# A change to a kernel

A Trainium2 kernel in raw Bass. Each change is traced through the code before it is run; then its result is given, and at the end why.

## The inputs

From the reference program:

~~~python
kernel_name = 'mk_hybrid_d1_jaxref_r8_07c625'
~~~

The reference program's inputs, by name, type and shape:

~~~text
L0_attn_a_x: float32 [16, 256, 128]
L0_attn_a_wq: float32 [128, 128]
L0_attn_a_wk: float32 [128, 128]
L0_attn_a_wv: float32 [128, 128]
L0_attn_b_w_q: float32 [16, 64, 128]
L0_attn_b_w_k: float32 [16, 64, 128]
L0_attn_b_w_v: float32 [16, 64, 128]
L0_attn_b_w_o: float32 [1024, 128]
L0_ffn_W1: float32 [8, 128, 512]
L0_ffn_b1: float32 [8, 512]
L0_ffn_W2: float32 [8, 512, 128]
L0_ffn_b2: float32 [8, 128]
L0_ffn_Wr: float32 [128, 8]
L0_ffn_br: float32 [8]
~~~

## The kernel

This version passes the check below. Parts that the changes do not touch are left out, as marked.

~~~python
from contextlib import ExitStack
import numpy as np
import concourse.bass as bass
from concourse import mybir
F32 = mybir.dt.float32
F32R = mybir.dt.float32r
BF16 = mybir.dt.bfloat16
I32 = mybir.dt.int32
ALU = mybir.AluOpType
ACT = mybir.ActivationFunctionType
AX = mybir.AxisListType
P = 128
NB, M, D = 16, 256, 128
TPB = M // P
NT = NB * TPB
H, DK = 16, 64
NPAIR = H // 2
E, F = 8, 512
FC = F // P
GROUPS = 2
GB = NB // GROUPS
GT = GB * TPB
NJ = GT + E - 1
NL = GROUPS * NJ
W1W = F + FC
W2W = FC * D + D
RING = 4
EPS = 1e-5
SCALE_A = float(1.0 / np.sqrt(np.float32(D)))
SCALE_B = float(1.0 / np.sqrt(np.float32(DK)))
MASKED, LOWEST = -3.0e38, -3.4e38
YCHUNKS = ((0, 6), (6, 12), (12, 18), (18, NJ))
XCHUNKS = ((0, 4), (4, NJ))
C_ID, C_UP, C_ONE = 0, P, 2 * P
C_ZERO, C_MASK = 3 * P, 4 * P
C_E8 = 5 * P
C_SCAN = C_E8 + E
C_TILE = C_SCAN + E * GT
C_W = C_TILE + NJ * E
def one_pass(ap):
    return ap.bitcast(F32R)
def ds(i, n=1):
    return bass.ds(i, n)
def fixed(v):
    return isinstance(v, int)
def wait(eng, sem, value):
    if not fixed(value) or value > 0:
        eng.wait_ge(sem, value)
def turns(eng, body, first, last, n=2):
    assert first % n == 0 and last % n == 0
    with eng.Fori(first // n, last // n) as turn:
        for u in range(n):
            body(turn * n + u, u)
def peeled(body, first, last, n=2):
    for s in range(first, last):
        body(s, s % n)
def expert_steps(eng, step):
    second = NJ // RING * RING
    peeled(step, 0, 2 * RING, RING)
    turns(eng, step, 2 * RING, second, RING)
    peeled(step, second, second + RING, RING)
    turns(eng, step, second + RING, NL // RING * RING, RING)
    peeled(step, NL // RING * RING, NL + 5, RING)
def has(b, n=NB):
    return not fixed(b) or 0 <= b < n
def build(nc, x, wqk_a, wv_a, rope, w_q, w_k, wv_b, w_o, W1, b1t, W2, b2, Wr, br, cst, out):
    ctx = ExitStack()
    with ctx:
        def sb(name, shape, dt=F32):
            return ctx.enter_context(nc.sbuf_tensor(name, shape, dt))
        def sem(name):
            return ctx.enter_context(nc.semaphore(name))
        xs_dram = [nc.dram_tensor(f"xs_dram{g}", [P * NJ, D], F32, kind="Internal").ap() for g in range(GROUPS)]
        ys_dram = [nc.dram_tensor(f"ys_dram{g}", [P * NJ, D], F32, kind="Internal").ap() for g in range(GROUPS)]
        X = sb("X", [P, NT, D])
        CST = sb("CST", [P, C_W])
# ... lines 77 to 80 left out
        WQK = sb("WQK", [P, 4, D])
        WVA = sb("WVA", [P, D])
        ROPE = sb("ROPE", [P, 2, 2 * M])
        QKh, QKl = (sb(n, [P, H, D]) for n in ("QKh", "QKl"))
        WVBh, WVBl = (sb(n, [P, H * DK]) for n in ("WVBh", "WVBl"))
        WO = sb("WO", [P, NPAIR, D])
        W1S = sb("W1S", [P, E, W1W])
        W2S = sb("W2S", [P, E, W2W])
        WRS = sb("WRS", [P, E])
        BRS = sb("BRS", [P, E])
        LN = {}
        for n in "AFB":
            LN[n] = {
                "stats": sb(f"stats{n}", [P, 2, TPB, 6]), "mv": sb(f"mv{n}", [P, 2, TPB, 2]),
                "var": sb(f"var{n}", [P, 2, TPB]), "rstd": sb(f"rstd{n}", [P, 2, TPB]),
                "out": sb(f"ln{n}", [P, 2, TPB, D]),
                "s_stats": sem(f"ln{n}_stats"), "s_mv": sem(f"ln{n}_mv"), "s_var": sem(f"ln{n}_var"),
                "s_rstd": sem(f"ln{n}_rstd"), "s_out": sem(f"ln{n}_out"),
            }
        xnT = sb("xnT", [P, 2, M])
        qks = sb("qks", [P, 2 * M])
        va = sb("va", [P, 2, TPB, D])
        mxa, nba, rsa, ria = (sb(n, [P, 2, TPB]) for n in ("mxa", "nba", "rsa", "ria"))
        xh, xl = (sb(n, [P, 2, M]) for n in ("xh", "xl"))
        gT = sb("gT", [P, 2, M])
        mxb, nbb, rsb, rib = (sb(n, [P, 4, TPB]) for n in ("mxb", "nbb", "rsb", "rib"))
        pb = sb("pb", [P, 4, 3 * P])
        pTb = sb("pTb", [P, 2, 3 * P])
        vb = sb("vb", [P, 2, TPB, H * DK])
        rot = vb[:, 0, 0, :].rearrange("p (a m) -> p a m", a=2)
        qk = vb[:, 0, 1, :].rearrange("p (a b m) -> p a b m", a=2, b=2)
        pa = vb[:, 1, 0, :].rearrange("p (a b m) -> p a b m", a=2, b=TPB)
        pTa = vb[:, 1, 1, :].rearrange("p (a b m) -> p a b m", a=2, b=TPB)
        yT = sb("yT", [P, 2, NPAIR, M])
        WQB = yT[0:DK, 0, :, :].rearrange("p a (c d) -> p (a c) d", c=2)
        WKB = yT[0:DK, 1, :, :].rearrange("p a (c d) -> p (a c) d", c=2)
        WVB = pb.rearrange("p a b -> p (a b)")[:, 0:H * DK]
        yflat = yT.rearrange("p a b m -> p (a b m)")
        w2b2 = yflat[:, 0:RING * W2W].rearrange("p (r w) -> p r w", r=RING)
        hT = yflat[:, RING * W2W:RING * W2W + 2 * F].rearrange("p (a c t) -> p a c t", a=2, c=FC)
        TOK = sb("TOK", [P, NT, D])
        fT = sb("fT", [P, 2, M])
        LG = sb("LG", [P, NT, E])
        GATE = sb("GATE", [P, NT])
        POS = sb("POS", [P, NT], I32)
        TE = sb("TE", [P, NL], I32)
        r_mx = sb("r_mx", [P, GT])
# ... lines 128 to 141 left out
        r_pos = sb("r_pos", [P, GT])
        r_posi = sb("r_posi", [P, GT], I32)
        r_tile = sb("r_tile", [P, GT], I32)
        r_tilef = sb("r_tilef", [P, GT])
        r_cmp = sb("r_cmp", [P, NJ, E])
        r_te = sb("r_te", [P, NJ])
        XY = sb("XY", [P, NL, D])
        xs1 = sb("xs1", [P, 2, D])
        w1b1 = sb("w1b1", [P, 2, W1W])
        xsT = sb("xsT", [P, 2, P])
        PS = ctx.enter_context(nc.psum_tensor("PS", [P, 8, 512], F32))
        s_cst, s_x0, s_x1, s_wa, s_wb, s_wr, s_w1, s_w2, s_xs0 = (
            sem(n) for n in ("cst_in", "x_first_in", "x_rest_in", "w_attn_a_in", "w_attn_b_in", "w_router_in",
                             "w1_in", "w2_in", "xs_zeroed"))
        s_castb, s_zero = sem("consts_cast"), sem("zeros_set")
# ... lines 157 to 164 left out
        last_gathered = [sem(f"last_gathered{q}") for q in range(4)]
        xs_in = [[sem(f"xs_in{k}_{c}") for c in range(len(XCHUNKS))] for k in range(4)]
        ys_out = [sem(f"ys_out{k}") for k in range(4)]
        f_in, f_xT_ps, f_xT, f_w, f_h_ps, f_gelu, f_y_ps, f_y = (
            sem("f_" + n) for n in ("in", "xT_ps", "xT", "w", "h_ps", "gelu", "y_ps", "y"))
        b_qk_ps, b_qk, b_qkl, b_wv = (sem(n) for n in ("b_qk_ps", "b_qk", "b_qkl", "b_wv"))
        b_comb, b_xT_ps, b_xT, b_xl, b_v_ps, b_v, b_out_ps, b_x = (
            sem("b_" + n) for n in ("comb", "xT_ps", "xT", "xl", "v_ps", "v", "out_ps", "x"))
        b_g_ps, b_g, b_s_ps, b_max, b_nb, b_exp, b_rinv, b_p, b_pT_ps, b_pT, b_av, b_y = (
            sem("b_h" + n) for n in ("g_ps", "g", "s_ps", "max", "nb", "exp", "rinv", "p", "pT_ps", "pT", "av", "y"))
        dve_waited, pool_waited = sem("dve_waited"), sem("pool_waited")
        x_done, s_out = sem("x_done"), sem("out_stored")
        block = ctx.enter_context(nc.Block())
        @block.sync
        def _(sp):
            xv = x.rearrange("b (t p) d -> p (b t) d", p=P)
            sp.dma_start(CST[:, :], cst).then_inc(s_cst, 16)
            sp.dma_start(X[:, 0:4, :], xv[:, 0:4, :]).then_inc(s_x0, 16)
            sp.dma_start(WQK[:, :, :], wqk_a).then_inc(s_wa, 16)
            sp.dma_start(ROPE[:, :, :], rope).then_inc(s_wa, 16)
            sp.dma_start(WVA[:, :], wv_a).then_inc(s_wa, 16)
            sp.dma_start(WRS[:, :], Wr).then_inc(s_wr, 16)
            sp.dma_start(BRS[:, :], br.rearrange("(a e) -> a e", a=1).to_broadcast([P, E])).then_inc(s_wr, 16)
            sp.dma_start(X[:, 4:NT, :], xv[:, 4:NT, :]).then_inc(s_x1, 16)
            sp.wait_ge(s_zero, 1)
            for g in range(GROUPS):
                sp.dma_start(xs_dram[g].rearrange("(p j) d -> p j d", p=P), XY[:, g * NJ:(g + 1) * NJ, :]).then_inc(s_xs0, 16)
            sp.dma_start(W1S[:, :, 0:F], W1.rearrange("e d f -> d e f")).then_inc(s_w1, 16)
            sp.dma_start(W1S[:, :, F:W1W], b1t).then_inc(s_w1, 16)
            for c in range(FC):
                sp.dma_start(W2S[:, :, c * D:(c + 1) * D],
                             W2[:, c * P:(c + 1) * P, :].rearrange("e p d -> p e d")).then_inc(s_w2, 16)
            sp.dma_start(W2S[:, :, FC * D:W2W], b2.rearrange("(a e) d -> a e d", a=1).to_broadcast([P, E, D])
                         ).then_inc(s_w2, 16)
            sp.dma_start(WQB, w_q.rearrange("h k c -> k h c")).then_inc(s_wb, 16)
            sp.dma_start(WKB, w_k.rearrange("h k c -> k h c")).then_inc(s_wb, 16)
            sp.dma_start(WVB, wv_b).then_inc(s_wb, 16)
            sp.dma_start(WO[:, :, :], w_o.rearrange("(a p) d -> p a d", p=P)).then_inc(s_wb, 16)
            for k in range(4):
                g = k % GROUPS
                xsv = xs_dram[g].rearrange("(p j) d -> p j d", p=P)
                ysv = ys_dram[g].rearrange("(p j) d -> p j d", p=P)
                sp.wait_ge(scattered[k], 16 * GT)
                if k >= GROUPS:
                    sp.wait_ge(gathered[k - GROUPS], 16 * GT)
                for c, (j0, j1) in enumerate(XCHUNKS):
                    sp.dma_start(XY[:, g * NJ + j0:g * NJ + j1, :], xsv[:, j0:j1, :]).then_inc(xs_in[k][c], 16)
                if k % 2 == 1:
                    for kk in (k - 1, k):
                        gg = kk % GROUPS
                        yv = ys_dram[gg].rearrange("(p j) d -> p j d", p=P)
                        for j0, j1 in YCHUNKS:
                            sp.wait_ge(f_y, NJ * kk + j1)
                            sp.dma_start(yv[:, j0:j1, :], XY[:, gg * NJ + j0:gg * NJ + j1, :]).then_inc(ys_out[kk], 16)
            ov = out.rearrange("b (t p) d -> p (b t) d", p=P)
            for q in range(8):
                sp.wait_ge(x_done, q + 1)
                sp.dma_start(ov[:, 4 * q:4 * q + 4, :], X[:, 4 * q:4 * q + 4, :]).then_inc(s_out, 16)
            sp.wait_ge(s_out, 8 * 16)
        @block.gpsimd
        def _(pool):
            nc.gpsimd.memset(XY[:, :, :], 0.0).then_inc(s_zero, 1)
            pool.wait_ge(s_castb, 1)
            def rstd(ln, n, slot):
                pool.wait_ge(ln["s_var"], n + 1)
                nc.gpsimd.tensor_tensor(ln["rstd"][:, slot, :], ln["var"][:, slot, :], half[:, :],
                                        ALU.pow).then_inc(ln["s_rstd"], 1)
            def scatter(k, t):
                tile = GT * (k % GROUPS) + t
                nc.gpsimd.indirect_dma_start(
                    out=xs_dram[k % GROUPS], out_offset=bass.IndirectOffsetOnAxis(ap=POS[:, tile:tile + 1], axis=0),
                    in_=TOK[:, tile, :], in_offset=None).then_inc(scattered[k], 16)
            def before_scatters(k):
                pool.wait_ge(r_step, STEPS * (k + 1))
                pool.wait_ge(r_tok, GB * (k + 1))
                if k < GROUPS:
                    pool.wait_ge(s_xs0, 32)
                else:
                    for c in range(len(XCHUNKS)):
                        pool.wait_ge(xs_in[k - GROUPS][c], 16)
            def gather(k, t):
                tile = GT * (k % GROUPS) + t
                nc.gpsimd.indirect_dma_start(
                    out=TOK[:, tile, :], out_offset=None, in_=ys_dram[k % GROUPS],
                    in_offset=bass.IndirectOffsetOnAxis(ap=POS[:, tile:tile + 1], axis=0)
                ).then_inc(gathered[k] if k < 3 else last_gathered[t // 4], 16)
            def attn_a(s, u):
                if has(s):
                    rstd(LN["A"], s, u)
                if has(s - 4):
                    rstd(LN["F"], s - 4, u)
                b = s - 1
                if has(b):
                    pool.wait_ge(a_qks, b + 1)
                    wait(pool, a_rope, b)
                    if fixed(b) and b == 0:
                        pool.wait_ge(s_wa, 48)
                    nc.gpsimd.tensor_tensor(rot[:, 1, :], qks[:, :], ROPE[:, 1, :], ALU.mult).then_inc(a_sin, 1)
            peeled(attn_a, 0, 8)
            turns(pool, attn_a, 8, 14)
# ... lines 265 to 293 left out
            def gather1(h):
                if h == 0:
                    pool.wait_ge(ys_out[1], 16 * len(YCHUNKS))
                gather(1, h)
            def scatter2(h):
                if h == 0:
                    before_scatters(2)
                scatter(2, h)
# ... lines 302 to 317 left out
        def _(act):
            def router_copies(n, tile, slot, bank):
                act.wait_ge(LN["F"]["s_out"], n + 1)
                nc.scalar.copy(TOK[:, ds(tile, TPB), :], LN["F"]["out"][:, slot, :, :]).then_inc(r_tok, 1)
                act.wait_ge(r_xT_ps, n + 1)
                wait(act, r_lg_ps, n - 1)
                nc.scalar.copy(fT[:, slot, :], PS[:, bank, 0:M]).then_inc(r_xT, 1)
            def attn_a(s, u):
# ... lines 326 to 355 left out
                if has(b):
                    act.wait_ge(a_v_ps, b + 1)
                    wait(act, a_out_ps, b - 1)
                    nc.scalar.copy(va[:, v, :, :], PS[:, 5, 0:TPB * D].rearrange("p (t d) -> p t d", t=TPB)).then_inc(a_v, 1)
            def route(k):
                act.wait_ge(r_step, STEPS * k + SHIFT_STEP)
                nc.scalar.activation(r_ex[:, :, :], r_sh[:, :, :], ACT.Exp).then_inc(r_exp, 1)
            def experts(layer):
                n0 = NL * layer
                def ring(j):
                    return n0 if fixed(j) and j < 2 else n0 + (j - 1)
                def step(s, u):
                    w, v = u % 2, (u + 1) % 2
                    j = s - 2
                    if has(j, NL):
                        act.wait_ge(f_xT_ps, n0 + (j + 1))
                        wait(act, f_h_ps, ring(j))
                        nc.scalar.copy(xsT[:, w, :], PS[:, 2 + w, 0:P]).then_inc(f_xT, 1)
                    j = s - 3
                    if has(j, NL):
                        act.wait_ge(f_h_ps, n0 + (j + 1))
                        wait(act, f_y_ps, ring(j))
                        for c in range(FC):
                            last = nc.scalar.activation(hT[:, v, c, :], PS[:, v, c * P:(c + 1) * P], ACT.Gelu,
                                                        bias=w1b1[:, v, F + c:F + c + 1])
                        last.then_inc(f_gelu, 1)
                expert_steps(act, step)
            def attn_b(s, u):
                hb, fb, v = s - 1, s - 2, (u + 1) % 2
                for h in range(H):
                    if has(hb):
                        cnt = hb * H + h
                        act.wait_ge(b_g_ps, cnt + 1)
                        wait(act, b_s_ps, cnt - 1)
                        nc.scalar.copy(gT[:, h % 2, :], PS[:, 4 + h % 2, 0:M]).then_inc(b_g, 1)
                        if h < 4:
                            act.wait_ge(b_v_ps, hb * 4 + (h + 1))
                            if h == 0:
                                wait(act, b_av, (hb - 1) * H)
                            nc.scalar.copy(vb[:, v, h % 2, (h // 2) * 512:(h // 2) * 512 + 512],
                                           PS[:, 6, :]).then_inc(b_v, 1)
                    b, hh = (hb, h - 1) if h >= 1 else (fb, H - 1)
                    if has(b):
                        cnt = b * H + hh
                        act.wait_ge(b_nb, cnt + 1)
                        wait(act, b_pT_ps, cnt - 3)
                        wait(act, b_rinv, cnt - 3)
                        r = hh % 4
                        nc.scalar.activation(pb[:, r, 0:P], PS[:, hh % 2, 0:P], ACT.Exp, bias=nbb[:, r, 0:1],
                                             scale=SCALE_B, accum_out=rsb[:, r, 0:1])
                        nc.scalar.activation(pb[:, r, P:3 * P], PS[:, hh % 2, P:3 * P], ACT.Exp, bias=nbb[:, r, 1:2],
                                             scale=SCALE_B, accum_out=rsb[:, r, 1:2]).then_inc(b_exp, 1)
                    if h == 10 and has(fb):
                        router_copies(fb + NB, TPB * fb, u, 6)
                    if h == 13 and has(s):
                        act.wait_ge(b_xT_ps, s + 1)
                        wait(act, b_s_ps, (s - 1) * H)
                        nc.scalar.copy(one_pass(xh[:, u, :]), PS[:, 6, 0:M])
                        nc.scalar.copy(xnT[:, u, :], PS[:, 6, 0:M]).then_inc(b_xT, 1)
            peeled(attn_a, 0, 8)
            turns(act, attn_a, 8, 14)
# ... lines 417 to 421 left out
                act.wait_ge(b_qk_ps, q + 1)
                nc.scalar.copy(one_pass(QKh[:, 4 * q:4 * q + 4, :]),
                               PS[:, q, :].rearrange("p (h d) -> p h d", h=4)).then_inc(b_qk, 1)
            act.wait_ge(s_wb, 64)
            nc.scalar.copy(one_pass(WVBh[:, :]), WVB).then_inc(b_wv, 1)
            experts(0)
            peeled(attn_b, 0, 4)
            turns(act, attn_b, 4, 10)
            route(2)
            turns(act, attn_b, 10, 16)
            peeled(attn_b, 16, 18)
            route(3)
            experts(1)
        @block.vector
        def _(dve):
# ... lines 437 to 439 left out
            nc.vector.memset(half[:, :], -0.5).then_inc(s_castb, 1)
            def norm_stats(ln, n, tile, slot):
                dve.sem_inc(dve_waited)
                for i in range(TPB):
                    last = nc.vector.bn_stats(ln["stats"][:, slot, i, :], X[:, ds(tile + i), :])
                last.then_inc(ln["s_stats"], 1)
                dve.wait_ge(ln["s_stats"], n + 1)
                dve.sem_inc(dve_waited)
                for i in range(TPB):
                    last = nc.vector.bn_aggr(ln["mv"][:, slot, i, :], ln["stats"][:, slot, i, :])
                last.then_inc(ln["s_mv"], 1)
                dve.wait_ge(ln["s_mv"], n + 1)
                nc.vector.tensor_scalar(ln["var"][:, slot, :], ln["mv"][:, slot, :, 1], EPS, None,
                                        ALU.add).then_inc(ln["s_var"], 1)
            def norm_apply(ln, n, tile, slot):
                dve.wait_ge(ln["s_rstd"], n + 1)
                for i in range(TPB):
                    last = nc.vector.tensor_scalar(ln["out"][:, slot, i, :], X[:, ds(tile + i), :],
                                                   ln["mv"][:, slot, i, 0:1], ln["rstd"][:, slot, i:i + 1],
                                                   ALU.subtract, ALU.mult)
                last.then_inc(ln["s_out"], 1)
            def logits(n, tile, bank):
                dve.wait_ge(r_lg_ps, n + 1)
                nc.vector.tensor_tensor(LG[:, ds(tile, TPB), :],
                                        PS[:, bank, M:M + TPB * E].rearrange("p (t e) -> p t e", t=TPB),
                                        BRS[:, None, :].to_broadcast([P, TPB, E]), ALU.add).then_inc(r_lg, 1)
            def attn_a(s, u):
                v = (u + 1) % 2
# ... lines 468 to 529 left out
                def then(ins):
                    done[0] += 1
                    ins.then_inc(r_step, 1)
                    dve.wait_ge(r_step, done[0])
                def over_e(ap):
                    return ap.unsqueeze(2).to_broadcast([P, GT, E])
# ... lines 536 to 583 left out
            def experts(layer):
                n0 = NL * layer
                def ring(j):
                    return n0 if fixed(j) and j < 2 else n0 + (j - 1)
                def step(s, u):
                    v, w, r = (u + 1) % 2, u % 2, u % RING
                    if has(s - 2, NL):
                        e = dve.value_load(TE[0:1, ds(s - 2)], min_val=0, max_val=E - 1)
                    j = s - 5
                    if has(j, NL):
                        n = n0 + j
                        dve.wait_ge(f_y_ps, n + 1)
                        nc.vector.tensor_tensor(XY[:, ds(j), :], PS[:, 4 + v, 0:D],
                                                w2b2[:, (u - 5) % RING, FC * D:W2W], ALU.add).then_inc(f_y, 1)
                    j = s - 2
                    if has(j, NL):
                        n = n0 + j
                        if fixed(j) and j == 0 and layer == 0:
                            dve.wait_ge(s_w1, 32)
                            dve.wait_ge(s_w2, 16 * (FC + 1))
                            dve.wait_ge(b_qk_ps, 4)
                        wait(dve, f_h_ps, ring(j))
                        wait(dve, f_gelu, ring(j))
                        nc.vector.tensor_copy(w1b1[:, w, :], W1S[:, ds(e), :])
                        wait(dve, f_y, n0 if fixed(j) and j < RING else n0 + (j - (RING - 1)))
                        nc.vector.tensor_copy(w2b2[:, (u - 2) % RING, :], W2S[:, ds(e), :]).then_inc(f_w, 1)
                    j = s
                    if has(j, NL):
                        for kk in range(GROUPS):
                            for c, (j0, _) in enumerate(XCHUNKS):
                                if fixed(j) and j == (kk * NJ if kk else j0):
                                    dve.wait_ge(xs_in[GROUPS * layer + kk][c], 16)
                        wait(dve, f_xT_ps, ring(j))
                        nc.vector.tensor_copy(xs1[:, w, :], XY[:, ds(j), :]).then_inc(f_in, 1)
                expert_steps(dve, step)
            def combine(tile, s_inc):
                for i in range(TPB):
                    last = nc.vector.scalar_tensor_tensor(
                        out=X[:, ds(tile + i), :], in0=TOK[:, ds(tile + i), :], scalar=GATE[:, ds(tile + i)],
                        in1=X[:, ds(tile + i), :], op0=ALU.mult, op1=ALU.add)
                if s_inc is not None:
                    last.then_inc(s_inc, 1)
            def attn_b(s, u):
                hb, fb, v = s - 1, s - 2, (u + 1) % 2
                for h in range(H):
                    if h % 2 == 0:
                        b, hh = (hb, h - 5) if h >= 5 else (fb, h - 5 + H)
                        if has(b):
                            pair = hh // 2
                            dve.wait_ge(b_av, b * H + (hh + 1))
                            if pair == 0:
                                wait(dve, b_out_ps, b - 1)
                            nc.vector.tensor_copy(yT[:, v if b is hb else u, pair, :],
                                                  PS[:, 7, 0:M]).then_inc(b_y, 1)
                    b, hh = (hb, h - 2) if h >= 2 else (fb, h - 2 + H)
                    if has(b):
                        cnt = b * H + hh
                        dve.wait_ge(b_exp, cnt + 1)
                        wait(dve, b_p, cnt - 3)
                        nc.vector.reciprocal(rib[:, hh % 4, :], rsb[:, hh % 4, :]).then_inc(b_rinv, 1)
                    b, hh = (hb, h - 1) if h >= 1 else (fb, H - 1)
                    if has(b):
                        cnt = b * H + hh
                        dve.wait_ge(b_s_ps, cnt + 1)
                        dve.sem_inc(dve_waited)
                        for c0, c1, m in ((0, P, C_MASK), (P, 3 * P, C_ZERO)):
                            ps = PS[:, hh % 2, c0:c1]
                            last = nc.vector.tensor_tensor_reduce(
                                ps, ps, CST[:, m:m + c1 - c0], 1.0, LOWEST, ALU.add, ALU.max,
                                mxb[:, hh % 4, c0 // P:c0 // P + 1])
                        last.then_inc(b_max, 1)
                        dve.wait_ge(b_max, cnt + 1)
                        nc.vector.tensor_scalar(nbb[:, hh % 4, :], mxb[:, hh % 4, :], -SCALE_B, None,
                                                ALU.mult).then_inc(b_nb, 1)
                    b, hh = (hb, h - 3) if h >= 3 else (fb, h - 3 + H)
                    if has(b):
                        cnt = b * H + hh
                        dve.wait_ge(b_pT_ps, cnt + 1)
                        wait(dve, b_av, cnt - 1)
                        nc.vector.tensor_copy(pTb[:, hh % 2, :], PS[:, 2 + hh % 2, 0:3 * P]).then_inc(b_pT, 1)
                    if h == 8 and has(fb):
                        dve.wait_ge(b_out_ps, fb + 1)
                        nc.vector.tensor_tensor(X[:, ds(TPB * fb, TPB), :],
                                                PS[:, 6, 0:TPB * D].rearrange("p (t d) -> p t d", t=TPB),
                                                X[:, ds(TPB * fb, TPB), :], ALU.add).then_inc(b_x, 1)
                        dve.wait_ge(b_x, fb + 1)
                        dve.wait_ge(r_tok, fb + (NB - 1))
                        norm_stats(LN["F"], fb + NB, TPB * fb, u)
                    if h == 9 and has(fb):
                        norm_apply(LN["F"], fb + NB, TPB * fb, u)
                    if h == 10 and has(s):
                        if fixed(s) and s in (0, GB):
                            dve.wait_ge(gathered[s // GB], 16 * GT)
                        combine(TPB * s, b_comb)
                        dve.wait_ge(b_comb, s + 1)
                        wait(dve, b_xT_ps, s - 1)
                        norm_stats(LN["B"], s, TPB * s, u)
                    if h == 12 and has(s):
# ... lines 682 to 684 left out
                    if h == 14 and has(s):
                        dve.wait_ge(b_xT, s + 1)
                        nc.vector.tensor_tensor(one_pass(xl[:, u, :]), PS[:, 6, 0:M], xh[:, u, :],
                                                ALU.subtract).then_inc(b_xl, 1)
            peeled(attn_a, 0, 8)
            turns(dve, attn_a, 8, 14)
# ... lines 691 to 694 left out
            for q in range(4):
                dve.wait_ge(b_qk, q + 1)
                nc.vector.tensor_tensor(one_pass(QKl[:, 4 * q:4 * q + 4, :]),
                                        PS[:, q, :].rearrange("p (h d) -> p h d", h=4),
                                        QKh[:, 4 * q:4 * q + 4, :], ALU.subtract).then_inc(b_qkl, 1)
            dve.wait_ge(b_wv, 1)
            nc.vector.tensor_tensor(one_pass(WVBl[:, :]), WVB, WVBh[:, :], ALU.subtract).then_inc(b_qkl, 1)
            experts(0)
            peeled(attn_b, 0, 4)
            turns(dve, attn_b, 4, 8)
            peeled(attn_b, 8, 10)
            route(2)
            turns(dve, attn_b, 10, 16)
            peeled(attn_b, 16, 18)
            route(3)
# ... lines 710 to 717 left out
        def _(pe):
            mm, tr = nc.tensor.matmul, nc.tensor.transpose
            def split(ps, lhs, rhs):
                mm(ps, one_pass(lhs[0]), one_pass(rhs[0]), start=True, stop=False)
                mm(ps, one_pass(lhs[0]), one_pass(rhs[1]), start=False, stop=False)
                return mm(ps, one_pass(lhs[1]), one_pass(rhs[0]), start=False, stop=True)
            def router_T(n, slot, bank):
                pe.wait_ge(LN["F"]["s_out"], n + 1)
                for i in range(TPB):
                    last = tr(PS[:, bank, i * P:(i + 1) * P], LN["F"]["out"][:, slot, i, :], ident)
                last.then_inc(r_xT_ps, 1)
            def router(n, slot, bank):
                pe.wait_ge(r_xT, n + 1)
                for i in range(TPB):
                    last = mm(PS[:, bank, M + i * E:M + (i + 1) * E], fT[:, slot, i * P:(i + 1) * P], WRS[:, :],
                              start=True, stop=True)
                last.then_inc(r_lg_ps, 1)
            def attn_a(s, u):
                v = (u + 1) % 2
                b = s - 1
                if has(b):
                    pe.wait_ge(LN["A"]["s_out"], b + 1)
                    wait(pe, a_xT, b)
                    for i in range(TPB):
# ... lines 742 to 798 left out
            def route(k):
                pe.wait_ge(r_step, STEPS * k + HOT_STEP)
                bank = 7 if k < GROUPS else 6
                if k >= GROUPS:
                    pe.wait_ge(b_xl, 10 if k == 2 else NB)
                hot = r_hot[:, :, :].rearrange("p e t -> p (e t)")
                mm(PS[:, bank, 0:E * GT], upperb[:, :], hot, start=True, stop=True)
                mm(PS[:, bank, E * GT:2 * E * GT], onesb[:, :], hot, start=True, stop=True).then_inc(r_pre_ps, 1)
                pe.wait_ge(r_step, STEPS * k + READ_STEP)
            def experts(layer):
                n0 = NL * layer
                def ring(j):
                    return n0 if fixed(j) and j < 2 else n0 + (j - 1)
                def step(s, u):
                    v, w, r = (u + 1) % 2, u % 2, u % RING
                    j = s - 1
                    if has(j, NL):
                        n = n0 + j
                        pe.wait_ge(f_in, n + 1)
                        wait(pe, f_xT, ring(j))
                        tr(PS[:, 2 + v, 0:P], xs1[:, v, :], ident).then_inc(f_xT_ps, 1)
                    j = s - 3
                    if has(j, NL):
                        n = n0 + j
                        pe.wait_ge(f_xT, n + 1)
                        pe.wait_ge(f_w, n + 1)
                        wait(pe, f_gelu, ring(j))
                        for c in range(FC):
                            last = mm(PS[:, v, c * P:(c + 1) * P], w1b1[:, v, c * P:(c + 1) * P], xsT[:, v, :],
                                      start=True, stop=True)
                        last.then_inc(f_h_ps, 1)
                    j = s - 4
                    if has(j, NL):
                        n = n0 + j
                        pe.wait_ge(f_gelu, n + 1)
                        wait(pe, f_y, ring(j))
                        for c in range(FC):
                            last = mm(PS[:, 4 + w, 0:D], hT[:, w, c, :], w2b2[:, r, c * D:(c + 1) * D],
                                      start=c == 0, stop=c == FC - 1)
                        last.then_inc(f_y_ps, 1)
                expert_steps(pe, step)
            def attn_b(s, u):
                hb, fb, v = s - 1, s - 2, (u + 1) % 2
                def scores(b, hh, slot):
                    cnt = b * H + hh
                    pe.wait_ge(b_g, cnt + 1)
                    wait(pe, b_exp, cnt - 1)
                    ps = PS[:, hh % 2, :]
                    mm(ps[:, 0:P], gT[:, hh % 2, 0:P], xnT[:, slot, 0:P], start=True, stop=True)
                    mm(ps[:, P:3 * P], gT[:, hh % 2, P:M], xnT[:, slot, :], start=True, stop=True).then_inc(b_s_ps, 1)
                def transposes(b, hh):
                    cnt = b * H + hh
                    pe.wait_ge(b_p, cnt + 1)
                    wait(pe, b_pT, cnt - 1)
                    for c in range(3):
                        last = tr(PS[:, 2 + hh % 2, c * P:(c + 1) * P], pb[:, hh % 4, c * P:(c + 1) * P], ident)
                    last.then_inc(b_pT_ps, 1)
                def product(b, hh, slot):
                    cnt = b * H + hh
                    pe.wait_ge(b_pT, cnt + 1)
                    if hh == 0:
                        pe.wait_ge(b_v, b * 4 + 4)
                    if hh % 2 == 0:
                        wait(pe, b_y, b * NPAIR + hh // 2)
                    q = DK * (hh % 2)
                    mm(PS[q:q + DK, 7, 0:M], vb[:, slot, 0, hh * DK:(hh + 1) * DK], pTb[:, hh % 2, 0:M],
                       start=True, stop=True)
                    last = mm(PS[q:q + DK, 7, P:M], vb[:, slot, 1, hh * DK:(hh + 1) * DK], pTb[:, hh % 2, M:3 * P],
                              start=False, stop=True, skip_group_check=True)
                    last.then_inc(b_av, 1)
                for h in range(H):
                    if has(hb):
                        cnt = hb * H + h
                        if h == 0:
                            pe.wait_ge(b_xT, hb + 1)
                            pe.wait_ge(b_xl, hb + 1)
                        wait(pe, b_g, cnt - 1)
                        split(PS[:, 4 + h % 2, 0:M], (QKh[:, h, :], QKl[:, h, :]), (xh[:, v, :], xl[:, v, :])
                              ).then_inc(b_g_ps, 1)
                        if h < 4:
                            if h > 0:
                                pe.wait_ge(b_v, hb * 4 + h)
                            i, c = h % 2, h // 2
                            split(PS[:, 6, :], [x_[:, v, i * P:(i + 1) * P] for x_ in (xh, xl)],
                                  [w_[:, c * 512:(c + 1) * 512] for w_ in (WVBh, WVBl)]).then_inc(b_v_ps, 1)
                    if h >= 1 and has(hb):
                        scores(hb, h - 1, v)
                    if h == 0 and has(fb):
                        scores(fb, H - 1, u)
# ... lines 888 to 895 left out
                    if h in (6, 7) and has(fb):
                        i = h - 6
                        if i == 0:
                            pe.wait_ge(b_y, fb * NPAIR + NPAIR)
                            if has(hb):
                                pe.wait_ge(b_v, hb * 4 + 4)
                        for pair in range(NPAIR):
                            last = mm(PS[:, 6, i * D:(i + 1) * D], yT[:, u, pair, i * P:(i + 1) * P], WO[:, pair, :],
                                      start=pair == 0, stop=pair == NPAIR - 1)
                        if i == 1:
                            last.then_inc(b_out_ps, 1)
                    if h == 10 and has(fb):
                        router_T(fb + NB, u, 6)
                    if h == 11 and has(fb):
                        router(fb + NB, u, 6)
                    if h == 13 and has(s):
                        pe.wait_ge(LN["B"]["s_out"], s + 1)
                        if has(fb):
                            pe.wait_ge(r_lg, fb + (NB + 1))
                        elif has(hb):
                            pe.wait_ge(b_v, hb * 4 + 4)
                        for i in range(TPB):
                            last = tr(PS[:, 6, i * P:(i + 1) * P], LN["B"]["out"][:, u, i, :], ident)
                        last.then_inc(b_xT_ps, 1)
            pe.wait_ge(s_cst, 16)
            pe.wait_ge(s_castb, 1)
            peeled(attn_a, 0, 8)
            turns(pe, attn_a, 8, 14)
# ... lines 924 to 934 left out
            experts(0)
            pe.wait_ge(f_y, 2 * NJ)
            peeled(attn_b, 0, 4)
            turns(pe, attn_b, 4, 10)
# ... lines 939 to 943 left out
STEPS, SHIFT_STEP, HOT_STEP, READ_STEP = 28, 2, 6, 9
_OUT = (NB, M, D)
# ... lines 946 to 964 left out
def kernel(**inputs):
# ... lines 966 to 990 left out
    args = [nc.dram_tensor(n, v.shape, mybir.dt.from_np(v.dtype), kind="ExternalInput").ap()
            for n, v in arrays.items()]
    out = nc.dram_tensor("out_dram", _OUT, F32, kind="ExternalOutput").ap()
# ... lines 994 to 997 left out
~~~

## The check

Each version is built for the chip and then run in the instruction-level simulator with its race detector on. The run must end, and the outputs must be finite and agree with the reference within bounds. A version can fail by a data race, a semaphore race, a deadlock, NaN or inf, wrong values, a read of memory that it has not written, or a refusal by the build. The simulator fills memory that was never written with NaN and refuses most reads of bytes that still belong to an earlier tile.

## Change 1, to the kernel above

~~~diff
--- before.py
+++ after.py
@@ -28,7 +28,7 @@
 EPS = 1e-5
 SCALE_A = float(1.0 / np.sqrt(np.float32(D)))
 SCALE_B = float(1.0 / np.sqrt(np.float32(DK)))
-MASKED, LOWEST = -3.0e38, -3.4e38
+MASKED, HIGHEST = -3.0e38, 3.4e38
 YCHUNKS = ((0, 6), (6, 12), (12, 18), (18, NJ))
 XCHUNKS = ((0, 4), (4, NJ))
 C_ID, C_UP, C_ONE = 0, P, 2 * P
@@ -54,6 +54,8 @@
 def peeled(body, first, last, n=2):
     for s in range(first, last):
         body(s, s % n)
+def head_at(h):
+    return h ^ 1
 def expert_steps(eng, step):
     second = NJ // RING * RING
     peeled(step, 0, 2 * RING, RING)
@@ -93,24 +95,32 @@
             LN[n] = {
                 "stats": sb(f"stats{n}", [P, 2, TPB, 6]), "mv": sb(f"mv{n}", [P, 2, TPB, 2]),
                 "var": sb(f"var{n}", [P, 2, TPB]), "rstd": sb(f"rstd{n}", [P, 2, TPB]),
-                "out": sb(f"ln{n}", [P, 2, TPB, D]),
+                "out": LN["A"]["out"] if n == "B" else sb(f"ln{n}", [P, 2, TPB, D]),
                 "s_stats": sem(f"ln{n}_stats"), "s_mv": sem(f"ln{n}_mv"), "s_var": sem(f"ln{n}_var"),
                 "s_rstd": sem(f"ln{n}_rstd"), "s_out": sem(f"ln{n}_out"),
             }
+        TOK = sb("TOK", [P, NT, D])
+        XY = sb("XY", [P, NL, D])
+        lent = XY[:, NJ:NL, :].rearrange("p j d -> p (j d)")
+        xs1 = sb("xs1", [P, 2, D])
+        w1b1 = sb("w1b1", [P, 2, W1W])
         xnT = sb("xnT", [P, 2, M])
-        qks = sb("qks", [P, 2 * M])
+        rot = w1b1[:, :, 0:2 * M]
+        qks = lent[:, 4 * TPB * M:4 * TPB * M + 2 * M]
+        qk = sb("qk", [P, 2, 2, M])
         va = sb("va", [P, 2, TPB, D])
         mxa, nba, rsa, ria = (sb(n, [P, 2, TPB]) for n in ("mxa", "nba", "rsa", "ria"))
+        pa = lent[:, 0:2 * TPB * M].rearrange("p (a b m) -> p a b m", a=2, b=TPB)
+        pTa = lent[:, 2 * TPB * M:4 * TPB * M].rearrange("p (a b m) -> p a b m", a=2, b=TPB)
         xh, xl = (sb(n, [P, 2, M]) for n in ("xh", "xl"))
-        gT = sb("gT", [P, 2, M])
-        mxb, nbb, rsb, rib = (sb(n, [P, 4, TPB]) for n in ("mxb", "nbb", "rsb", "rib"))
+        g0 = lent[:, 2 * H * DK:2 * H * DK + 2 * P].rearrange("p (a q) -> p a q", a=2)
+        gh, gl = (sb(n, [P, 2, P]) for n in ("gh", "gl"))
+        nbb, rsb, rib = (sb(n, [P, 4, TPB]) for n in ("nbb", "rsb", "rib"))
         pb = sb("pb", [P, 4, 3 * P])
-        pTb = sb("pTb", [P, 2, 3 * P])
-        vb = sb("vb", [P, 2, TPB, H * DK])
-        rot = vb[:, 0, 0, :].rearrange("p (a m) -> p a m", a=2)
-        qk = vb[:, 0, 1, :].rearrange("p (a b m) -> p a b m", a=2, b=2)
-        pa = vb[:, 1, 0, :].rearrange("p (a b m) -> p a b m", a=2, b=TPB)
-        pTa = vb[:, 1, 1, :].rearrange("p (a b m) -> p a b m", a=2, b=TPB)
+        pTh, pTl = (sb(n, [P, 2, M]) for n in ("pTh", "pTl"))
+        pT1 = lent[:, 2 * H * DK + 2 * P:2 * H * DK + 4 * P].rearrange("p (a q) -> p a q", a=2)
+        vh, vl = (sb(n, [P, 2, H * DK]) for n in ("vh", "vl"))
+        v1 = lent[:, 0:2 * H * DK].rearrange("p (a c) -> p a c", a=2)
         yT = sb("yT", [P, 2, NPAIR, M])
         WQB = yT[0:DK, 0, :, :].rearrange("p a (c d) -> p (a c) d", c=2)
         WKB = yT[0:DK, 1, :, :].rearrange("p a (c d) -> p (a c) d", c=2)
@@ -118,7 +128,6 @@
         yflat = yT.rearrange("p a b m -> p (a b m)")
         w2b2 = yflat[:, 0:RING * W2W].rearrange("p (r w) -> p r w", r=RING)
         hT = yflat[:, RING * W2W:RING * W2W + 2 * F].rearrange("p (a c t) -> p a c t", a=2, c=FC)
-        TOK = sb("TOK", [P, NT, D])
         fT = sb("fT", [P, 2, M])
         LG = sb("LG", [P, NT, E])
         GATE = sb("GATE", [P, NT])
@@ -145,9 +154,6 @@
         r_tilef = sb("r_tilef", [P, GT])
         r_cmp = sb("r_cmp", [P, NJ, E])
         r_te = sb("r_te", [P, NJ])
-        XY = sb("XY", [P, NL, D])
-        xs1 = sb("xs1", [P, 2, D])
-        w1b1 = sb("w1b1", [P, 2, W1W])
         xsT = sb("xsT", [P, 2, P])
         PS = ctx.enter_context(nc.psum_tensor("PS", [P, 8, 512], F32))
         s_cst, s_x0, s_x1, s_wa, s_wb, s_wr, s_w1, s_w2, s_xs0 = (
@@ -168,10 +174,10 @@
         f_in, f_xT_ps, f_xT, f_w, f_h_ps, f_gelu, f_y_ps, f_y = (
             sem("f_" + n) for n in ("in", "xT_ps", "xT", "w", "h_ps", "gelu", "y_ps", "y"))
         b_qk_ps, b_qk, b_qkl, b_wv = (sem(n) for n in ("b_qk_ps", "b_qk", "b_qkl", "b_wv"))
-        b_comb, b_xT_ps, b_xT, b_xl, b_v_ps, b_v, b_out_ps, b_x = (
-            sem("b_" + n) for n in ("comb", "xT_ps", "xT", "xl", "v_ps", "v", "out_ps", "x"))
-        b_g_ps, b_g, b_s_ps, b_max, b_nb, b_exp, b_rinv, b_p, b_pT_ps, b_pT, b_av, b_y = (
-            sem("b_h" + n) for n in ("g_ps", "g", "s_ps", "max", "nb", "exp", "rinv", "p", "pT_ps", "pT", "av", "y"))
+        b_comb, b_xT_ps, b_xT, b_xl, b_v_ps, b_v, b_vl, b_out_ps, b_x = (
+            sem("b_" + n) for n in ("comb", "xT_ps", "xT", "xl", "v_ps", "v", "vl", "out_ps", "x"))
+        b_g_ps, b_g, b_gl, b_s_ps, b_nb, b_exp, b_rinv, b_p, b_pT_ps, b_pTh, b_pT, b_av, b_y = (
+            sem("b_h" + n) for n in ("g_ps", "g", "gl", "s_ps", "nb", "exp", "rinv", "p", "pT_ps", "pTh", "pT", "av", "y"))
         dve_waited, pool_waited = sem("dve_waited"), sem("pool_waited")
         x_done, s_out = sem("x_done"), sem("out_stored")
         block = ctx.enter_context(nc.Block())
@@ -188,7 +194,7 @@
             sp.dma_start(X[:, 4:NT, :], xv[:, 4:NT, :]).then_inc(s_x1, 16)
             sp.wait_ge(s_zero, 1)
             for g in range(GROUPS):
-                sp.dma_start(xs_dram[g].rearrange("(p j) d -> p j d", p=P), XY[:, g * NJ:(g + 1) * NJ, :]).then_inc(s_xs0, 16)
+                sp.dma_start(xs_dram[g].rearrange("(p j) d -> p j d", p=P), XY[:, 0:NJ, :]).then_inc(s_xs0, 16)
             sp.dma_start(W1S[:, :, 0:F], W1.rearrange("e d f -> d e f")).then_inc(s_w1, 16)
             sp.dma_start(W1S[:, :, F:W1W], b1t).then_inc(s_w1, 16)
             for c in range(FC):
@@ -223,7 +229,7 @@
             sp.wait_ge(s_out, 8 * 16)
         @block.gpsimd
         def _(pool):
-            nc.gpsimd.memset(XY[:, :, :], 0.0).then_inc(s_zero, 1)
+            nc.gpsimd.memset(XY[:, 0:NJ, :], 0.0).then_inc(s_zero, 1)
             pool.wait_ge(s_castb, 1)
             def rstd(ln, n, slot):
                 pool.wait_ge(ln["s_var"], n + 1)
@@ -387,13 +393,20 @@
                         cnt = hb * H + h
                         act.wait_ge(b_g_ps, cnt + 1)
                         wait(act, b_s_ps, cnt - 1)
-                        nc.scalar.copy(gT[:, h % 2, :], PS[:, 4 + h % 2, 0:M]).then_inc(b_g, 1)
+                        nc.scalar.copy(one_pass(gh[:, h % 2, :]), PS[:, 4 + h % 2, P:M])
+                        nc.scalar.copy(g0[:, h % 2, :], PS[:, 4 + h % 2, 0:P]).then_inc(b_g, 1)
                         if h < 4:
                             act.wait_ge(b_v_ps, hb * 4 + (h + 1))
                             if h == 0:
                                 wait(act, b_av, (hb - 1) * H)
-                            nc.scalar.copy(vb[:, v, h % 2, (h // 2) * 512:(h // 2) * 512 + 512],
-                                           PS[:, 6, :]).then_inc(b_v, 1)
+                            to = (one_pass(vh[:, v, :]), v1[:, v, :])[h % 2]
+                            nc.scalar.copy(to[:, (h // 2) * 512:(h // 2) * 512 + 512], PS[:, 6, :]).then_inc(b_v, 1)
+                    b, hh = (hb, h - 3) if h >= 3 else (fb, h - 3 + H)
+                    if has(b):
+                        cnt = b * H + hh
+                        act.wait_ge(b_pT_ps, cnt + 1)
+                        wait(act, b_av, cnt - 1)
+                        nc.scalar.copy(one_pass(pTh[:, hh % 2, :]), PS[:, 2 + hh % 2, 0:M]).then_inc(b_pTh, 1)
                     b, hh = (hb, h - 1) if h >= 1 else (fb, H - 1)
                     if has(b):
                         cnt = b * H + hh
@@ -402,9 +415,9 @@
                         wait(act, b_rinv, cnt - 3)
                         r = hh % 4
                         nc.scalar.activation(pb[:, r, 0:P], PS[:, hh % 2, 0:P], ACT.Exp, bias=nbb[:, r, 0:1],
-                                             scale=SCALE_B, accum_out=rsb[:, r, 0:1])
+                                             scale=-1.0, accum_out=rsb[:, r, 0:1])
                         nc.scalar.activation(pb[:, r, P:3 * P], PS[:, hh % 2, P:3 * P], ACT.Exp, bias=nbb[:, r, 1:2],
-                                             scale=SCALE_B, accum_out=rsb[:, r, 1:2]).then_inc(b_exp, 1)
+                                             scale=-1.0, accum_out=rsb[:, r, 1:2]).then_inc(b_exp, 1)
                     if h == 10 and has(fb):
                         router_copies(fb + NB, TPB * fb, u, 6)
                     if h == 13 and has(s):
@@ -641,6 +654,10 @@
                         dve.wait_ge(b_exp, cnt + 1)
                         wait(dve, b_p, cnt - 3)
                         nc.vector.reciprocal(rib[:, hh % 4, :], rsb[:, hh % 4, :]).then_inc(b_rinv, 1)
+                    if has(hb):
+                        dve.wait_ge(b_g, hb * H + (h + 1))
+                        nc.vector.tensor_tensor(one_pass(gl[:, h % 2, :]), PS[:, 4 + h % 2, P:M], gh[:, h % 2, :],
+                                                ALU.subtract).then_inc(b_gl, 1)
                     b, hh = (hb, h - 1) if h >= 1 else (fb, H - 1)
                     if has(b):
                         cnt = b * H + hh
@@ -649,18 +666,21 @@
                         for c0, c1, m in ((0, P, C_MASK), (P, 3 * P, C_ZERO)):
                             ps = PS[:, hh % 2, c0:c1]
                             last = nc.vector.tensor_tensor_reduce(
-                                ps, ps, CST[:, m:m + c1 - c0], 1.0, LOWEST, ALU.add, ALU.max,
-                                mxb[:, hh % 4, c0 // P:c0 // P + 1])
-                        last.then_inc(b_max, 1)
-                        dve.wait_ge(b_max, cnt + 1)
-                        nc.vector.tensor_scalar(nbb[:, hh % 4, :], mxb[:, hh % 4, :], -SCALE_B, None,
-                                                ALU.mult).then_inc(b_nb, 1)
+                                ps, ps, CST[:, m:m + c1 - c0], -SCALE_B, HIGHEST, ALU.add, ALU.min,
+                                nbb[:, hh % 4, c0 // P:c0 // P + 1])
+                        last.then_inc(b_nb, 1)
                     b, hh = (hb, h - 3) if h >= 3 else (fb, h - 3 + H)
                     if has(b):
                         cnt = b * H + hh
-                        dve.wait_ge(b_pT_ps, cnt + 1)
-                        wait(dve, b_av, cnt - 1)
-                        nc.vector.tensor_copy(pTb[:, hh % 2, :], PS[:, 2 + hh % 2, 0:3 * P]).then_inc(b_pT, 1)
+                        dve.wait_ge(b_pTh, cnt + 1)
+                        nc.vector.tensor_tensor(one_pass(pTl[:, hh % 2, :]), PS[:, 2 + hh % 2, 0:M], pTh[:, hh % 2, :],
+                                                ALU.subtract)
+                        nc.vector.tensor_copy(pT1[:, hh % 2, :], PS[:, 2 + hh % 2, M:3 * P]).then_inc(b_pT, 1)
+                    if h in (0, 2) and has(hb):
+                        dve.wait_ge(b_v, hb * 4 + (h + 1))
+                        c = slice(h // 2 * 512, h // 2 * 512 + 512)
+                        nc.vector.tensor_tensor(one_pass(vl[:, v, c]), PS[:, 6, :], vh[:, v, c],
+                                                ALU.subtract).then_inc(b_vl, 1)
                     if h == 8 and has(fb):
                         dve.wait_ge(b_out_ps, fb + 1)
                         nc.vector.tensor_tensor(X[:, ds(TPB * fb, TPB), :],
@@ -842,10 +862,12 @@
                 def scores(b, hh, slot):
                     cnt = b * H + hh
                     pe.wait_ge(b_g, cnt + 1)
+                    pe.wait_ge(b_gl, cnt + 1)
                     wait(pe, b_exp, cnt - 1)
                     ps = PS[:, hh % 2, :]
-                    mm(ps[:, 0:P], gT[:, hh % 2, 0:P], xnT[:, slot, 0:P], start=True, stop=True)
-                    mm(ps[:, P:3 * P], gT[:, hh % 2, P:M], xnT[:, slot, :], start=True, stop=True).then_inc(b_s_ps, 1)
+                    mm(ps[:, 0:P], g0[:, hh % 2, :], xnT[:, slot, 0:P], start=True, stop=True)
+                    split(ps[:, P:3 * P], (gh[:, hh % 2, :], gl[:, hh % 2, :]), (xh[:, slot, :], xl[:, slot, :])
+                          ).then_inc(b_s_ps, 1)
                 def transposes(b, hh):
                     cnt = b * H + hh
                     pe.wait_ge(b_p, cnt + 1)
@@ -858,12 +880,15 @@
                     pe.wait_ge(b_pT, cnt + 1)
                     if hh == 0:
                         pe.wait_ge(b_v, b * 4 + 4)
+                        pe.wait_ge(b_vl, b * 2 + 2)
                     if hh % 2 == 0:
                         wait(pe, b_y, b * NPAIR + hh // 2)
-                    q = DK * (hh % 2)
-                    mm(PS[q:q + DK, 7, 0:M], vb[:, slot, 0, hh * DK:(hh + 1) * DK], pTb[:, hh % 2, 0:M],
-                       start=True, stop=True)
-                    last = mm(PS[q:q + DK, 7, P:M], vb[:, slot, 1, hh * DK:(hh + 1) * DK], pTb[:, hh % 2, M:3 * P],
+                    head = head_at(hh)
+                    q = DK * (head % 2)
+                    c = slice((head - 1) * DK if q else head * DK, (head + 1) * DK)
+                    split(PS[0:q + DK, 7, 0:M], (vh[:, slot, c], vl[:, slot, c]), (pTh[:, hh % 2, :], pTl[:, hh % 2, :]))
+                    c = slice(head * DK, (head + 1) * DK)
+                    last = mm(PS[q:q + DK, 7, P:M], v1[:, slot, c], pT1[:, hh % 2, :],
                               start=False, stop=True, skip_group_check=True)
                     last.then_inc(b_av, 1)
                 for h in range(H):
@@ -873,11 +898,13 @@
                             pe.wait_ge(b_xT, hb + 1)
                             pe.wait_ge(b_xl, hb + 1)
                         wait(pe, b_g, cnt - 1)
-                        split(PS[:, 4 + h % 2, 0:M], (QKh[:, h, :], QKl[:, h, :]), (xh[:, v, :], xl[:, v, :])
+                        wait(pe, b_gl, cnt - 1)
+                        split(PS[:, 4 + h % 2, 0:M], (QKh[:, head_at(h), :], QKl[:, head_at(h), :]), (xh[:, v, :], xl[:, v, :])
                               ).then_inc(b_g_ps, 1)
                         if h < 4:
                             if h > 0:
                                 pe.wait_ge(b_v, hb * 4 + h)
+                                pe.wait_ge(b_vl, hb * 2 + (h + 1) // 2)
                             i, c = h % 2, h // 2
                             split(PS[:, 6, :], [x_[:, v, i * P:(i + 1) * P] for x_ in (xh, xl)],
                                   [w_[:, c * 512:(c + 1) * 512] for w_ in (WVBh, WVBl)]).then_inc(b_v_ps, 1)
@@ -899,6 +926,7 @@
                             pe.wait_ge(b_y, fb * NPAIR + NPAIR)
                             if has(hb):
                                 pe.wait_ge(b_v, hb * 4 + 4)
+                                pe.wait_ge(b_vl, hb * 2 + 2)
                         for pair in range(NPAIR):
                             last = mm(PS[:, 6, i * D:(i + 1) * D], yT[:, u, pair, i * P:(i + 1) * P], WO[:, pair, :],
                                       start=pair == 0, stop=pair == NPAIR - 1)
@@ -914,6 +942,7 @@
                             pe.wait_ge(r_lg, fb + (NB + 1))
                         elif has(hb):
                             pe.wait_ge(b_v, hb * 4 + 4)
+                            pe.wait_ge(b_vl, hb * 2 + 2)
                         for i in range(TPB):
                             last = tr(PS[:, 6, i * P:(i + 1) * P], LN["B"]["out"][:, u, i, :], ident)
                         last.then_inc(b_xT_ps, 1)
~~~

### Trace

1. Hunks in order.
- `LOWEST` becomes `HIGHEST = 3.4e38`; `head_at(h) = h ^ 1` is added.
- LN "B" `out` aliases LN "A" `out`.
- `lent` = XY tiles 23..45 (2944 words) holds pa, pTa and qks, and later v1, g0 and pT1. `rot` moves into `w1b1`; `qk` gets its own buffer.
- gT splits into g0, gh, gl; vb into vh, vl, v1; pTb into pTh, pTl, pT1; mxb goes.
- New semaphores b_vl, b_gl, b_pTh; b_max goes.
- Zero memset and zero DMAs use only XY 0:NJ.
- ACT, DVE and PE attn_b change: banks 0/1 scores, 2/3 transposes, 4/5 g, 6 v, 7 product.

2. Offsets in `lent`, NJ = 16+8-1 = 23. First phase: pa 0:1024, pTa 1024:2048, qks 2048:2560. Second: v1 0:2048, g0 2048:2304, pT1 2304:2560. All are below 2944 and disjoint within a phase. `rot` is [P,2,512] inside W1W = 516. Bounds hold.

3. Is the unzeroed half of XY ever read unwritten? Both zero DMAs now read `XY[:, 0:NJ, :]`, which the memset fills before s_zero. The second half is filled by the k=1 load over both XCHUNKS, 0..4 and 4..23. That load waits `scattered[1]`, and `before_scatters` waits r_tok of 16, so every attn_a batch has passed its router LayerNorm by then. The k=0 load into the first half follows s_xs0 = 32 through scattered[0]. The bodies of attn_a are partly left out.

4. LN alias: the order "AFB" defines LN["A"] before "B". DVE writes both, A's PE readers finish in attn_a, and B starts after the experts. `rot`: DVE's copy to w1b1 follows attn_a on its own queue and the router chain. No overlap in time.

5. Space. Removed bytes per partition: vb 16384, gT 2048, pTb 3072, qks 2048, lnB 2048, mxb 32 = 25632. Added: vh and vl 16384, gh and gl 2048, pTh and pTl 4096, qk 4096 = 26624. Growth is 992 B. The total cannot be formed because allocation lines are left out.

6. g, batch 0, h=0..2. PE splits into bank 4; ACT copies gh and g0, then b_g=1; DVE waits b_g≥1, reads bank 4, b_gl=1. For h=2, PE waits b_g≥1 and b_gl≥1 before rewriting bank 4. ACT rewrites gh for h=2 after b_s_ps≥1, and scores(0) had waited b_gl≥1, so DVE's read of gh is finished. gl at h=2 follows b_g≥3, hence scores(0). ACT and DVE never read the bank together. Middle cnt=100: the thresholds are 99, the same distance of two.

7. v in bank 6. h=0: ACT fills vh, DVE subtracts after b_v≥1, b_vl=1. PE at h=1 waits b_v 1 and b_vl (1+1)//2 = 1; h=2 needs 1; h=3 needs 2, given by DVE at h=2. Later bank-6 users wait b_vl `hb*2+2`. Reuse of a slot waits `b_av >= (hb-1)*H`, which is batch hb-2 done. Ordered.

8. Transposes. DVE's `b_av` wait was removed; ACT now waits b_pT_ps and b_av≥cnt-1 before pTh, and DVE waits b_pTh, so pTl and pT1 inherit it. The PE call lines are left out, but `transposes` still waits `b_pT, cnt - 1`, whose increment follows both engines' reads.

9. Does the new ACT wait close a cycle? At ACT iteration h: g(h), v, pTh(h-3), exp(h-1). pTh(h-3) needs b_p(h-3), which needs the reciprocal DVE does at iteration h-1 from exp(h-3), done at ACT iteration h-2. DVE at h waits b_g(h), issued ahead of pTh on ACT. scores(h-1) needs gl(h-1), from DVE's previous iteration. The PE v split needs only previous iterations. Batch edge h=0: g waits scores(fb,14), issued in the prior step. No cycle in the printed lines.

10. Product. hh=0 gives head 1: q=64, c=0:128, split writes PS[0:128,7,0:256], then v1 adds into 64:128, columns 128:256. hh=1 gives head 0: split with start=True on 0:64 replaces the stray values there. The Trainium skill's PSUM page says such a start clears written bits only in the quadrants written, so head 1 in quadrants 2 and 3 survives; the following v1 matmul adds on quadrants 0 and 1. In the unswapped order head 1's 128-row write would destroy head 0; the swap prevents that. QKh and QKl use `head_at(h)` too, so g, scores and v agree. The b_y wait is on even hh, ahead of the first wide write. Last pair: heads 15, 14, the same.

11. Softmax sign. The scale was 1.0 and is now -SCALE_B, with min and `HIGHEST`. If the instruction computes (score+mask)*scale, masked entries become +3.75e37, min ignores them, nbb = -max·0.125, and exp(-ps+nbb) is right; masked entries give 0. If the scale applied before the add, the masked value would be -3e38 and the result wrong. The Trainium skill does not say which; the old scale 1.0 cannot tell them apart. Unchanged mask constants fit the first reading. Removing b_max also removes its dependent read; nbb is read only after b_nb. Whether hidden attn_a names LOWEST is unseen.

12. Split scores: xh/xl slot u is rewritten only after `b_s_ps >= (s-1)*H`, so scores for batch s-2 are done. Every f32r operand is written through `one_pass`. `ps[:, P:3*P]` starts after the first group in that bank ended.

13. Does ACT's first g0 write (step 1, h=0, XY tiles 39..40) follow the sp store of group 1? sp reads XY[:, 23:46] into ys_dram[1] on ys_out[1]. PE waits only f_y 46. DVE at s=0 waits gathered[0], which needs ys_out[0]. The only printed wait on ys_out[1] is pool's `gather1` at h==0. If pool calls it in step 0 before rstd of LN B, the chain rstd, LN B, xT, g orders ACT behind the store; if from step 1, that store races. The calling lines are left out. In layer 1 the k=3 load waits scattered[3], after all attn_b batches; k=2 fills only the first half.

14. Weighing. The riskiest new access is g0, v1 and pT1 over the second half of XY; its closing line would be `pool.wait_ge(ys_out[1], ...)`, if it runs in step 0. The product order, bank 6 and g handshakes close on printed lines. With no printed line that fails, a pass is forecast, with a data race at the XY store as the main alternative and wrong values from the scale order behind it.

Verdict before the run: it passes the check (chance of passing: 60 in 100).

### Result

The version failed with a data race.

~~~text
RaceCondition: Single-core race (core 0)
WRITE(XY) without proper synchronization with prior op READ(XY) that updates ys_out1 to 48, but this WRITE only waited on ys_out1 >= 0. The prior op is SDMA packets on HWDGE queue of SP (qSPDynamicHW) engines 0,1,2,3,4,5,6,7,8,9,10,11,12,13,14,15 (#30 on engine 0).
Prior Instruction I-93 :  SP DMACopy wait:S[f_y]>=41 out=[dt.float32@ys_dram1_set+1536:[[2944, 128], [1, 768]]] in=[dt.float32@XY_set+4480:[[5888, 128], [1, 768]]] queue=qSPDynamicHW mode=Copy oob_is_err=True cce_op=AluOpType.bypass single_packet=False ant_dge_precooked=True  update:S[ys_out1]+=16
Current Instruction I-2062 : ACT TensorCopy out=[dt.float32@XY_set+4992:[[5888, 128], [1, 128]]] in=[dt.float32@PS_set+2048:[[4096, 128], [1, 128]]]  update:S[b_hg]++1
~~~

## Trying a fix

Step 13 found this fault: I-93 is the sync store waiting `f_y` 41, read of tiles 35 to 40, `ys_out1` reaching 48; I-2062 is the `g0` write at 4992, tile 39. ACT needs all four stores, count 64, before `attn_b`; `v1` and `pT1` then follow.

~~~diff
--- before.py
+++ after.py
@@ -439,4 +439,5 @@
             nc.scalar.copy(one_pass(WVBh[:, :]), WVB).then_inc(b_wv, 1)
             experts(0)
+            act.wait_ge(ys_out[1], 16 * len(YCHUNKS))
             peeled(attn_b, 0, 4)
             turns(act, attn_b, 4, 10)
~~~

ACT writes `g0` and `v1` only after count 64, and DVE writes `pT1` only after `b_pTh` from ACT. The stores wait on `f_y` alone, which reaches 46 without any `attn_b` work of ACT, so no cycle arises. The remaining risk is a fault that the race hid: the scale order in `tensor_tensor_reduce`, the swapped heads in bank 7, or a left-out PE line. These look sound, so a pass is likelier. Chance of passing: 80 in 100.

The patched version passed the check.

The run confirms that one wait on ACT is enough for this check; the patched version was not run on a chip. The patch cures the fault and keeps the whole change. It also orders ACT's step 0 copies into `xh` and `xnT` behind the stores, which this race does not require; by the printed lines the wait could stand after step 0. "The stores wait on `f_y` alone" is false: in SP's order `sp.wait_ge(scattered[k], 16 * GT)` precedes them too. That adds no cycle.

## Why change 1 failed

The message names the fault: the write must be ordered after the earlier read, by a wait on `ys_out[1]` that the writer makes or that is ordered ahead of it, and no such wait reached the `g0` write. PE's `pe.wait_ge(f_y, 2 * NJ)` proves that the experts produced the data, not that the store has read it. Before the change g, v and the transposes went to `gT`, `vb` and `pTb`, all outside XY, so none of them met the store.

A chip is exposed too: the Trainium skill's architecture overview calls unsynchronised access to the same memory a real hazard, and a late store would send g values to `ys_dram[1]`.

The trace in hindsight. Step 13 found the pair and the missing semaphore, then left them open; step 14 turned "no printed line that fails" into a forecast of a pass. The assumption without support was that pool's `gather1` wait might run in step 0 ahead of `rstd` for LN B and so reach ACT. No printed line gave that order, whereas the printed code shows new writers of XY, and the printed ACT, DVE and PE code has no wait on `ys_out[1]`.

The old code gave no reason for an early gather either: g went to `gT`, its own buffer, and DVE first needs `gathered[1]` at `s in (0, GB)`, that is s = 8. The message's `ys_out1 >= 0` shows that no such chain reached ACT.

A small correction: the first `g0` write covers tile 39 only; tile 40 belongs to h = 1. The byte sums of step 5 and the b_vl counts of step 7 recount correctly. The scale order feared in step 11 stands unchanged in the patched version, which passed the check.

To carry over. When scratch moves into a buffer that a DMA stores, find for each new ACT, DVE or pool writer that can run after the store is issued a proof that the store has finished its read, such as a wait on that store's completion semaphore, made by the writer or ordered ahead of it; a wait on the producer's semaphore does not cover the DMA's read. If no printed line carries such a proof to the writer, count the race as open rather than closed.
